# Two-layer Flamingo block: gated cross-attention and routed expert feed-forward

A Trainium2 kernel in raw Bass, and a series of changes to it. Each change is traced through the code, then its result is given.

The kernel builds one Python list, `schedule`, and the compute engines walk it in order, so they share a program order of items such as v0, k0, q0, attend, up and down. Eight PSUM tensors serve as banks: `plan` gives each fill a bank and a number, `bank_full` counts finished fills, `bank_read` counts their evacuations, and `open_bank` waits for earlier reads. ACT and DVE or Pool split some fp32 operands into hi and lo F32R parts, and `product` forms its result from three matmuls. SBUF tensors inside a closed `ExitStack` give their bytes to the tensors allocated next, so reads of the old tensor must end before the new one is written. The sync, ACT and Pool queues issue the loads, the scatters to HBM, the returns and the output stores, each counted on semaphores.

## The inputs

The reference program's inputs, by name, type and shape:

~~~text
x: float32 [8, 128, 128]
ctx_1024: float32 [8, 120, 128]
g_xattn: float32 [2]
g_ffn: float32 [2]
L0_xattn_ln_gamma: float32 [128]
L0_xattn_ln_beta: float32 [128]
L0_xattn_w_q: float32 [128, 1024]
L0_xattn_w_kv: float32 [128, 2048]
L0_xattn_w_out: float32 [1024, 128]
L0_xattn_b_out: float32 [128]
L0_xattn_gate: float32 [1]
L0_ffn_gate_w: float32 [128, 8]
L0_ffn_gate_b: float32 [8]
L0_ffn_w1: float32 [8, 128, 256]
L0_ffn_b1: float32 [8, 256]
L0_ffn_w2: float32 [8, 256, 128]
L0_ffn_b2: float32 [8, 128]
L1_xattn_Wq: float32 [128, 128]
L1_xattn_bq: float32 [128]
L1_xattn_Wk: float32 [128, 128]
L1_xattn_bk: float32 [128]
L1_xattn_Wv: float32 [128, 128]
L1_xattn_bv: float32 [128]
L1_ffn_Wr1: float32 [128, 32]
L1_ffn_br1: float32 [32]
L1_ffn_Wr2: float32 [32, 8]
L1_ffn_br2: float32 [8]
L1_ffn_Ws1: float32 [128, 512]
L1_ffn_bs1: float32 [512]
L1_ffn_Ws2: float32 [512, 128]
L1_ffn_bs2: float32 [128]
L1_ffn_We1: float32 [8, 128, 512]
L1_ffn_be1: float32 [8, 512]
L1_ffn_We2: float32 [8, 512, 128]
L1_ffn_be2: float32 [8, 128]
~~~

## The kernel

This version passes the check below. Parts that the changes do not touch are left out, as marked.

~~~python
import concourse.bass as bass
from concourse import mybir
from contextlib import ExitStack
F32 = mybir.dt.float32
F32R = mybir.dt.float32r
BF16 = mybir.dt.bfloat16
I32 = mybir.dt.int32
U32 = mybir.dt.uint32
ALU = mybir.AluOpType
ACT = mybir.ActivationFunctionType
AX = mybir.AxisListType.X
BANKS = 8
EPS = 1e-5
def flamingo_kernel(nc: bass.Bass, t, out: bass.AP):
    B, TOK, C = t["x"].shape
    SK = t["ctx_1024"].shape[1]
    INNER = t["L0_xattn_w_q"].shape[1]
    DH = 64
    H = INNER // DH
    CH = INNER // 128
    N = B * TOK
    HALF = N // 2
    HB = B // 2
    KHALF = HB * SK
    SCALE0 = float(DH) ** -0.5
    SCALE1 = float(C) ** -0.5
    E = t["L0_ffn_w1"].shape[0]
# ... lines 28 to 32 left out
    HG = 4
    GROUPS = H // HG
    STEPS = B * GROUPS
    TILES = 2 * HALF // 128 + E - 1
    TG = 4
    TGROUPS = -(-TILES // TG)
    SLOTS = TILES * 128
    PAGES = HALF // 128
    RING = 3
    CW = C + 2
    FREE = 1 + 2 * HALF
    def group_tiles(g):
        return range(TG * g, min(TG * (g + 1), TILES))
    LT, LPV, LY = 3, 4, 7
    X0, X0N = "x", "x normed"
    schedule = []
    def expert_units(p):
        return [(1, p, e) for e in range(E)]
    def route_items(n, p):
        return [("logits", n, p), ("top", n, p), ("hot", n, p), ("weights", n, p), ("wT", n, p), ("b2", n, p)]
    def tile_items(lag=2):
        for j in range(TILES + lag):
            if j < TILES:
                if j % TG == TG - 2 and j // TG + 1 < TGROUPS:
                    schedule.append(("gT", j // TG + 1))
                schedule.append(("upt", j))
            if j >= lag:
                schedule.append(("dnt", j - lag))
    def norm_items(n, p):
        return [("stats", n, p), ("xhat", n, p), ("xT", n, p)]
    AHEAD = 7
# ... lines 64 to 68 left out
    def add_units(mine, between):
        rest = list(between)
        def some():
            if rest:
                schedule.extend(rest.pop(0))
        for n, p, e in mine:
            u = unit_at[(n, p, e)]
            schedule.extend(("up", n, p, e, c) for c in range(chunks_of[n]))
            some()
            if u:
                schedule.append(("down", *units[u - 1]))
            some()
        return rest
    def parts_of(unit):
        return [("part", *unit, i) for i in range(HB)]
    def add_second_units(mine, between, last, into_last):
        rest = list(between)
        summed = []
        def some():
            if rest:
                schedule.extend(rest.pop(0))
        for unit in mine:
            schedule.extend(("up", *unit, c) for c in range(0, HC1 // 2))
            if last is not None and last[0] == 1:
                schedule.append(("down", *last))
                last = None
            schedule.extend(summed)
            some()
            schedule.extend(("up", *unit, c) for c in range(HC1 // 2, HC1))
            some()
            if last is not None:
# ... lines 100 to 104 left out
            last = unit
        schedule.extend(parts_of(last)[0:HB // 2])
        schedule.extend(summed)
        schedule.extend(into_last)
        schedule.extend(parts_of(last)[HB // 2:])
        schedule.append(("down", *last))
        return rest
    def one_by_one(items):
        return [[item] for item in items]
    schedule += [("ctxT", 0), ("split", "w_v", 0), ("split", "w_v", 1), ("ctxT", 1)]
    schedule += [("v0", 0, 0), ("v0", 0, 1), ("stats", X0, 0), ("v0", 1, 0), ("v0", 1, 1)]
    schedule += [("split", "w_k", 0), ("xhat", X0, 0), ("stats", X0, 1), ("v0", 2, 0), ("v0", 2, 1)]
    schedule += [("stats", X0N, 0), ("split", "w_k", 1), ("xhat", X0, 1), ("v0", 3, 0), ("v0", 3, 1)]
    schedule += [("cols",), ("xhat", X0N, 0), ("stats", X0N, 1), ("v0", 4, 0), ("v0", 4, 1)]
    schedule += [("split", "w_q", 0), ("xhat", X0N, 1), ("split", "w_q", 1)]
    schedule += [("v0", b, p) for b in range(5, B) for p in range(2)]
    for c in range(CH):
        schedule += [("k0", c, p) for p in range(2)]
        schedule += {3: [("xT", 0, 0)], 4: [("xT", 0, 1)], 7: [("xbias", 0)]}.get(c, [])
    schedule += [("q0", c, 0) for c in range(CH)]
    late_queries = ((0, 1, 2, 3), (4, 5, 6, 7))
    for i, chunks in enumerate(late_queries):
        schedule.append(("attend", i))
        schedule += [("q0", c, 1) for c in chunks]
    first_done = HB * GROUPS - 1 + LY + 1
    early = first_done - 5
    ahead = {early: ("stats", 1, (0, HB // 2)), early + 1: ("xhat", 1, (0, HB // 2))}
    spaced = dict(zip((0, 1, 4, 7, 8, 9, 10, 12), [("stats", 1, (HB // 2, HB)), ("xhat", 1, (HB // 2, HB)),
                                                   ("xT", 1, 0), *route_items(1, 0)[:-1]]))
    tail = expert_units(0)[:3]
    for i in range(len(late_queries), STEPS + LY):
        schedule.append(("attend", i))
        if 4 <= i < 4 + 2 * E and i % 2 == 0:
            schedule.append(("split", "w1", (i - 4) // 2))
        if i in ahead:
            schedule.append(ahead[i])
        if i - first_done in spaced:
            schedule.append(spaced[i - first_done])
        if i in (STEPS, STEPS + 2, STEPS + 4):
            add_units([tail.pop(0)], [])
    n_tail = 3 - len(tail)
    def with_gaps(items, after):
        return [part for item in items for part in ([[item], []] if item[0] in after else [[item]])]
    attend1 = {p: with_gaps(norm_items(2, p) + [("q1", p), ("s1", p), ("s1exp", p), ("pT1", p), ("o1", p)], ("xhat",))
               for p in range(2)}
    into_ff1 = [[("stats", 3, 0)], [("xhat", 3, 0)], [], [], [("xT", 3, 0)], [("r1", 0)],
                [("xbias", 3, 0), ("logits", 3, 0), ("lexp", 3, 0)]]
    splits = [("split", "we1", i) for i in range(E + 1)]
    rest = add_units(expert_units(0)[n_tail:], [[("stats", 1, 1), ("b2", 1, 0)]] + one_by_one(
        [("xhat", 1, 1), ("k1", 0), ("xT", 1, 1), ("logits", 1, 1), ("top", 1, 1), ("v1", 0),
         ("hot", 1, 1), ("weights", 1, 1), ("k1", 1), ("v1", 1), ("wT", 1, 1), ("b2", 1, 1)]))
    chain = [[]] + attend1[0] + into_ff1
    chain = [(rest[k] if k < len(rest) else []) + items for k, items in enumerate(chain)]
    chain = [splits[k:k + 1] + items for k, items in enumerate(chain)]
    chain[0] = [("consts",)] + chain[0]
    rest = add_units(expert_units(1), chain)
# ... lines 161 to 175 left out
    def by_scalar(item):
        return item[0] == "v0" or item[2] == 1 or (item[0] == "q0" and item[1] % 2 == 1)
    def part_key(item):
        _, n, p, e, i = item
        return ("down2" if (n, p, e) == units[-1] and i >= HB // 2 else "down", n, p, e)
    fill_at = {}
    fills_of_bank = [0] * BANKS
    def plan(key, bank):
        fill_at[key] = (bank, fills_of_bank[bank])
        fills_of_bank[bank] += 1
    FILLS = ("ctxT", "cols", "v0", "k0", "xT", "q0", "logits", "wT", "b2", "k1", "v1", "q1", "s1", "pT1", "o1",
             "r1", "up", "rank", "bias", "gT", "upt")
    S0_BANKS = (0, 1, 5, 7)
    turn = downs = 0
    step = -1
    for item in schedule:
        if item[0] in FILLS and 0 <= step < STEPS + LY - 1:
            spare = (4, 6) if item[0] == "q0" else (0, 1) if item[0] == "up" else (6,)
            plan(item, spare[turn % len(spare)])
            turn += 1
        elif item[0] in FILLS:
            plan(item, turn % 6)
            turn += 1
        elif item[0] == "dnt" or (item[0] == "down" and item[1] == 1):
            plan(item, 6 + downs % 2)
            downs += 1
        elif item[0] == "part" and (item[4] == 0 or item[1:] == (*units[-1], HB // 2)):
            plan(part_key(item), 6 + downs % 2)
            downs += 1
        elif item[0] == "attend":
            i = step = item[1]
            if i < STEPS and i % 2 == 0:
                plan(("s0", i), S0_BANKS[i % 4])
                plan(("s0", i + 1), S0_BANKS[i % 4 + 1])
            if 0 <= i - LT < STEPS:
                plan(("pT0", i - LT), 2 + i % 2)
            if 0 <= i - LPV < STEPS and (i - LPV) % 2:
                plan(("o0", i - LPV), 4)
            if 0 <= i - LY < STEPS and (i - LY) % GROUPS == GROUPS - 1:
                plan(("y0", (i - LY) // GROUPS), 6)
    with ExitStack() as ctx:
        def sb(name, shape, dt=F32):
            return ctx.enter_context(nc.sbuf_tensor(f"{name}_sb", shape, dt))
        def sem(name):
            return ctx.enter_context(nc.semaphore(name))
        bank = [ctx.enter_context(nc.psum_tensor(f"bank{i}", [128, 512], F32)) for i in range(BANKS)]
        bank_full = [sem(f"bank_full{i}") for i in range(BANKS)]
        bank_read = [sem(f"bank_read{i}") for i in range(BANKS)]
        def ps(key):
            return bank[fill_at[key][0]]
        def full(key):
            return bank_full[fill_at[key][0]]
        def read(key):
            return bank_read[fill_at[key][0]]
        def wait_full(eng, key):
            b, n = fill_at[key]
            eng.wait_ge(bank_full[b], n + 1)
        def wait_read(eng, key):
            b, n = fill_at[key]
            eng.wait_ge(bank_read[b], n + 1)
        def open_bank(eng, key):
            b, n = fill_at[key]
            if n:
                eng.wait_ge(bank_read[b], n)
            return bank[b]
        x = sb("x", [128, B, C])
        ctx_tok = sb("ctx_tok", [SK, B, C])
        ctxT = sb("ctxT", [C, B * SK])
        xnT_hi, xnT_lo = sb("xnT_hi", [C, N], F32R), sb("xnT_lo", [C, N], F32R)
        xhat_wide = sb("xhat", [128, B, CW])
        xhat = xhat_wide[:, :, 0:C]
        xnT = sb("xnT", [C, N])
        w_q = sb("w_q", [C, INNER])
        w_kv = sb("w_kv", [C, 2 * INNER])
        w_out = sb("w_out", [128, CH, C])
        w1 = sb("w1", [C, E, HID0])
        w2 = sb("w2", [128, E, HC0, C])
        we2 = sb("we2", [128, E + 1, HC1, C])
        wqkv1 = sb("wqkv1", [C, 3, C])
        gate_w = sb("gate_w", [C, E])
        wr1 = sb("wr1", [C, R1])
        wr2 = sb("wr2", [R1, E])
        b2_0 = sb("b2_0", [E, C])
        b2_1 = sb("b2_1", [E, C])
        ROW_B1, ROW_BE1, ROW_BS1 = 0, E * HC0, E * HC0 + E * HC1
        ROW_G = ROW_BS1 + HC1
        ROWS = ROW_G + 5
        col_rows_all = sb("col_rows", [128, CW])
        col_rows, zero_rows = col_rows_all[0:ROWS, 0:128], col_rows_all[64:128]
        cols = sb("cols", [128, ROWS])
        GAMMA, BETA, BQ, BK, BR1 = range(ROW_G, ROW_G + 5)
        b_out_row = sb("b_out_row", [128, C])
        bv_row = sb("bv_row", [SK, C])
# ... lines 269 to 278 left out
        mv = sb("mv", [128, B, 2])
        veps = sb("veps", [128, B])
        rstd = sb("rstd", [128, B])
        logits = sb("logits", [128, B, E])
        probs = sb("probs", [128, B, E])
        small = sb("small", [128, B])
        small2 = sb("small2", [128, B])
        psum1 = sb("psum1", [128, B])
        top = sb("top", [128, B, 8])
        top_at = sb("top_at", [128, B, 8], U32)
        top_atf = sb("top_atf", [128, B, 8])
        topw = sb("topw", [128, B, 2])
        wts = sb("wts", [128, B, E])
        wtsT = ctx_tok[0:E, :, :].rearrange("p b c -> p (b c)")
        with ExitStack() as turn1:
            def sb1(name, shape, dt=F32):
                return turn1.enter_context(nc.sbuf_tensor(f"{name}_sb", shape, dt))
            ctxT_hi, ctxT_lo = sb1("ctxT_hi", [C, B * SK], F32R), sb1("ctxT_lo", [C, B * SK], F32R)
        with ExitStack() as turn1:
            w1_hi, w1_lo = sb1("w1_hi", [C, E, HID0], F32R), sb1("w1_lo", [C, E, HID0], F32R)
        w1_after = sb("w1_after", [C, 2 * E * HID0])
        with ExitStack() as turn1:
            w_q_hi, w_q_lo = sb1("w_q_hi", [C, INNER], F32R), sb1("w_q_lo", [C, INNER], F32R)
        hot = sb("hot", [128, 2, B, E])
        hotw = sb("hotw", [128, 2, HB, E])
        pT0_all = sb("pT0", [128, 2, HG, 128])
        pT0_own = pT0_all[0:SK]
        p0_ring = sb("p0", [128, 4, HG, SK])
        negmax = sb("negmax", [128, 2, HG])
        sum0 = sb("sum0", [128, 2, HG])
        recip0 = sb("recip0", [128, 2, HG])
        p0 = [p0_ring[:, (i + 2) % 4] for i in range(4)]
        with ExitStack() as turn1:
            w_v_hi, w_v_lo = sb1("w_v_hi", [C, INNER], F32R), sb1("w_v_lo", [C, INNER], F32R)
            w_k_hi, w_k_lo = sb1("w_k_hi", [C, INNER], F32R), sb1("w_k_lo", [C, INNER], F32R)
        with ExitStack() as turn1:
            qT = sb1("qT", [128, CH, N])
            kT = sb1("kT", [128, CH, B * SK])
            v0 = sb1("v0", [SK, B, H, DH])
        we1 = sb("we1", [C, E + 1, HID1])
        we1_hi, we1_lo = sb("we1_hi", [C, E + 1, HID1], F32R), sb("we1_lo", [C, E + 1, HID1], F32R)
        be1 = sb("be1", [E, HID1])
        before_m = sb("before_m", [128, 128], BF16)
        ones_m = sb("ones_m", [128, 128], BF16)
        lower_e = sb("lower_e", [128, E, E])
        iota_j = sb("iota_j", [128, TILES])
        iota_p = sb("iota_p", [128, 1])
        filled = sb("filled", [128, PAGES])
        sel = sb("sel", [128, HB + 1, E], BF16)
# ... lines 328 to 334 left out
        slots = sb("slots", [128, 2, HB], I32)
        targets = sb("targets", [128, TILES], I32)
        target_f = sb("target_f", [128, TILES])
        second = sb("second", [128, TILES])
        pad_f = sb("pad_f", [128, TILES])
        free_row = sb("free_row", [128, TILES])
        skipped = sb("skipped", [128, E])
        page_of = sb("page_of", [128, TILES], I32)
        page_f = sb("page_f", [128, TILES])
        past = sb("past", [128, TILES, E])
        tile_ef = sb("tile_ef", [128, TILES])
        tile_e = sb("tile_e", [128, TILES], I32)
        tile_hot = sb("tile_hot", [E, TILES])
        bias_t = sb("bias_t", [128, HC1, TILES])
        comb_w = sb("comb_w", [128, HB, 2])
        hT = sb("hT", [128, 2, HC1, HALF])
        q1T = sb("q1T", [C, N])
        k1T = sb("k1T", [C, B * SK])
        v1 = sb("v1", [SK, B, C])
        r1T = sb("r1T", [R1, N])
        p1 = p0_ring[:].rearrange("p r h k -> p (r h) k")[:, 0:B, :]
        pT1 = w_out[0:SK]
        oT = w_kv[:, :].rearrange("p (r c q) -> p r c q", r=2, q=128)
        def w1_tile(j):
            per = E * HID0 // HID1
            if j < per:
                return w1[:].rearrange("p e h -> p (e h)")[:, HID1 * j:HID1 * (j + 1)]
            if j < 2 * per:
                return w2[:].rearrange("p e k c -> p (e k c)")[:, HID1 * (j - per):HID1 * (j - per + 1)]
            return w1_after[:, HID1 * (j - 2 * per):HID1 * (j - 2 * per + 1)]
        x_rows_wide = w_kv[:, 0:TILES * CW].rearrange("p (j c) -> p j c", c=CW)
        x_rows = x_rows_wide[:, :, 0:C]
# ... lines 367 to 370 left out
        xs_hbm = nc.dram_tensor("xs_hbm", (E * HALF + 128, CW), F32).ap()
        ys_hbm = nc.dram_tensor("ys_hbm", (FREE + SLOTS, C), F32).ap()
# ... lines 373 to 375 left out
        parts = {
            "w_v": (w_kv[:, INNER:], w_v_hi[:], w_v_lo[:]),
            "w_k": (w_kv[:, 0:INNER], w_k_hi[:], w_k_lo[:]),
            "w_q": (w_q[:], w_q_hi[:], w_q_lo[:]),
            "w1": tuple(w[:].rearrange("p e h -> p (e h)") for w in (w1, w1_hi, w1_lo)),
            "we1": tuple(w[:].rearrange("p e h -> p (e h)") for w in (we1, we1_hi, we1_lo)),
        }
        loaded = {}
        for name in ("ctx_0", "ctx_1", "x", "w_v", "w_k", "w_q", "w_out", "cols", "w1", "w2", "we1", "we2", "wqkv1",
                     "router", "rows", "b_out", "gates", "be1", "xs_clear"):
            loaded[name] = sem(f"loaded_{name}")
# ... lines 387 to 423 left out
        def split_cols(name, i):
            width = HID0 if name == "w1" else 512
            return slice(width * i, width * (i + 1))
        def half_of(p):
            if isinstance(p, tuple):
                return slice(*p)
            return slice(HB * p, HB * (p + 1))
        def bcast_rows(src, rows):
            return src.rearrange("(a n) -> a n", a=1).partition_broadcast(rows)
        block = ctx.enter_context(nc.Block())
        LOAD_COUNT = {"cols": 8, "rows": 4, "gates": 3, "router": 5, "wqkv1": 3, "we1": 2, "we2": 2}
        def wait_loaded(eng, name):
            eng.wait_ge(loaded[name], 16 * LOAD_COUNT.get(name, 1))
        row = lambda v: v.rearrange("(a n) -> a n", a=1)
        @block.sync
        def _(sp):
            def load(dst, src, name):
                sp.dma_start(dst, src).then_inc(loaded[name], 16)
            load(ctx_tok[:, 0:HB], t["ctx_1024"][0:HB].rearrange("b s c -> s b c"), "ctx_0")
            load(w_kv[:, INNER:], t["L0_xattn_w_kv"][:, INNER:], "w_v")
            load(ctx_tok[:, HB:B], t["ctx_1024"][HB:B].rearrange("b s c -> s b c"), "ctx_1")
            load(x[:], t["x"].rearrange("b s c -> s b c"), "x")
            load(w_kv[:, 0:INNER], t["L0_xattn_w_kv"][:, 0:INNER], "w_k")
            load(w_q[:], t["L0_xattn_w_q"], "w_q")
            sp.wait_ge(zeroed, 1)
            load(col_rows[ROW_B1:ROW_BE1, :], t["L0_ffn_b1"].rearrange("e (k p) -> (e k) p", p=128), "cols")
            load(col_rows[ROW_BE1:ROW_BS1, :], t["L1_ffn_be1"].rearrange("e (k p) -> (e k) p", p=128), "cols")
            load(col_rows[ROW_BS1:ROW_G, :], t["L1_ffn_bs1"].rearrange("(k p) -> k p", p=128), "cols")
            load(col_rows[GAMMA:GAMMA + 1, :], row(t["L0_xattn_ln_gamma"]), "cols")
            load(col_rows[BETA:BETA + 1, :], row(t["L0_xattn_ln_beta"]), "cols")
            load(col_rows[BQ:BQ + 1, :], row(t["L1_xattn_bq"]), "cols")
            load(col_rows[BK:BK + 1, :], row(t["L1_xattn_bk"]), "cols")
            load(col_rows[BR1:BR1 + 1, 0:R1], row(t["L1_ffn_br1"]), "cols")
            load(gates[:, 0:2], bcast_rows(t["g_xattn"], 128), "gates")
            load(gates[:, 2:4], bcast_rows(t["g_ffn"], 128), "gates")
            load(gates[:, 4:5], bcast_rows(t["L0_xattn_gate"], 128), "gates")
            load(b_out_row[:], bcast_rows(t["L0_xattn_b_out"], 128), "b_out")
            load(w_out[:], t["L0_xattn_w_out"].rearrange("(k p) c -> p k c", p=128), "w_out")
            load(w1[:], t["L0_ffn_w1"].rearrange("e c h -> c e h"), "w1")
            load(w2[:], t["L0_ffn_w2"].rearrange("e (k p) c -> p e k c", p=128), "w2")
            load(we2[:, 0:E], t["L1_ffn_We2"].rearrange("e (k p) c -> p e k c", p=128), "we2")
            load(we2[:, E], t["L1_ffn_Ws2"].rearrange("(k p) c -> p k c", p=128), "we2")
            load(xs_hbm.rearrange("(j s) c -> s j c", s=64),
                 zero_rows.unsqueeze(1).broadcast_to([64, E * HALF // 64 + 2, CW]), "xs_clear")
            wait_full(sp, ("s0", STEPS - 1))
            wait_full(sp, ("o0", STEPS - 1))
            load(we1[:, 0, :], t["L1_ffn_Ws1"], "we1")
            load(we1[:, 1:], t["L1_ffn_We1"].rearrange("e c h -> c e h"), "we1")
            load(be1[:], t["L1_ffn_be1"], "be1")
            e_regs = [ctx.enter_context(sp.register(f"w1_of_tile{j}")) for j in range(TILES)]
            page_regs = [ctx.enter_context(sp.register(f"page_of_tile{j}")) for j in range(TILES)]
            sp.wait_ge(tile_e_ready, 1)
            sp.reg_load(e_regs, tile_e[0:1, :])
            sp.reg_load(page_regs, page_of[0:1, :])
            wait_read(sp, ("down", 1, 1, E - 1))
            def load_w1(js):
                for j in js:
                    e = sp.snap(e_regs[j], min_val=0, max_val=E - 1)
                    sp.dma_start(w1_tile(j), t["L1_ffn_We1"][bass.ds(e, 1), :, :].rearrange("a c h -> (a c) h")) \
                        .then_inc(w1_landed[j], 16)
            load_w1(range(0, TG))
            sp.wait_ge(scattered, 16 * 2 * HB)
            pages = xs_hbm.rearrange("(j s) c -> j s c", s=128)
            for g in range(TGROUPS):
                for j in group_tiles(g):
                    page = sp.snap(page_regs[j], min_val=0, max_val=E * PAGES)
                    sp.dma_start(x_rows_wide[:, j, :], pages[bass.ds(page, 1), :, :].rearrange("a s c -> (a s) c")) \
                        .then_inc(xs_landed[j], 16)
                load_w1(range(TG * (g + 1), min(TG * (g + 2), TILES)))
            sp.wait_ge(returned, 16 * TILES)
            for i in range(HB):
                for k in range(2):
                    at = HALF * k + 1 + 128 * i
                    sp.dma_start(y_of[:, k, i, :], ys_hbm[at:at + 128, :]).then_inc(gathered[i], 16)
            for i, b in enumerate([*range(HB, B), *range(0, HB, 2)]):
                sp.wait_ge(x_ready, i + 1 if b >= HB else HB + b + 1)
                sp.dma_start(out[b], x[:, b, :]).then_inc(stored, 16)
            sp.wait_ge(stored, 16 * B)
        @block.gpsimd
        def _(pool):
            nc.gpsimd.memset(col_rows_all[:], 0.0).then_inc(zeroed, 1)
            nc.gpsimd.memset(ident[:], 0.0).then_inc(pool_chain, 1)
            pool.wait_ge(pool_chain, 1)
            nc.gpsimd.affine_select(out=ident[:], in_=ident[:], compare_op=ALU.not_equal, fill=1.0,
                                    base=0, pattern=[[-1, 128]], channel_multiplier=1).then_inc(ident_ready, 1)
            nc.gpsimd.memset(minus_half[:], -0.5).then_inc(consts_ready, 1)
            for e in range(E):
                nc.gpsimd.memset(iota_e[:, e:e + 1], float(e)).then_inc(consts_ready, 1)
            pool.wait_ge(consts_ready, E + 1)
            def load(dst, src, name):
                pool.dma_start(dst, src).then_inc(loaded[name], 16)
            late = [
                (bv_row[:], bcast_rows(t["L1_xattn_bv"], SK), "rows"),
# ... lines 517 to 529 left out
            for item in schedule:
                if item[0] == "split":
                    splits += 1
                    if item[1] != "w_v":
                        raw, hi, lo = parts[item[1]]
                        at = split_cols(*item[1:])
                        pool.wait_ge(hi_ready, splits)
                        nc.gpsimd.tensor_tensor(lo[:, at], raw[:, at], hi[:, at].bitcast(F32), ALU.subtract) \
                            .then_inc(lo_ready_pool, 1)
                    if item == ("split", "w_q", 1):
                        for load_args in late[:4]:
                            load(*load_args)
                elif item[0] == "attend" and 0 <= item[1] - 1 < STEPS:
                    j = item[1] - 1
                    pool.wait_ge(recip_ready, j + 1)
                    nc.gpsimd.tensor_tensor(p0[j % 4], p0[j % 4], recip0[:, j % 2, :].unsqueeze(2)
                                            .broadcast_to([128, HG, SK]), ALU.mult).then_inc(probs_ready, 1)
                    if 8 <= j < len(late) + 4:
                        load(*late[j - 4])
                elif item[0] == "consts":
                    wait_full(pool, ("s0", STEPS - 1))
                    wait_full(pool, ("o0", STEPS - 1))
                    nc.gpsimd.memset(ones_m[:], 1.0).then_inc(pool_chain, 1)
                    nc.gpsimd.memset(lowers[:], 1.0).then_inc(pool_chain, 1)
                    pool.wait_ge(pool_chain, 3)
                    nc.gpsimd.affine_select(out=before_m[:], in_=ones_m[:], compare_op=ALU.is_gt, fill=0.0,
                                            base=0, pattern=[[1, 128]], channel_multiplier=-1) \
# ... lines 557 to 560 left out
                    for j in range(TILES):
                        nc.gpsimd.memset(iota_j[:, j:j + 1], float(j)).then_inc(tables_ready, 1)
                    for m in range(PAGES):
                        nc.gpsimd.memset(filled[:, m:m + 1], 128.0 * m).then_inc(tables_ready, 1)
                    nc.gpsimd.memset(sel[:, HB, :], 0.0).then_inc(tables_ready, 1)
                    for b in range(HB):
                        nc.gpsimd.iota(xhat_wide[:, HB + b, C:C + 1], [[0, 1]], base=1 + 128 * b, channel_multiplier=1,
                                       allow_small_or_imprecise_dtypes=True).then_inc(tables_ready, 1)
                    nc.gpsimd.iota(free_row[:], [[128, TILES]], base=FREE, channel_multiplier=1,
                                   allow_small_or_imprecise_dtypes=True).then_inc(tables_ready, 1)
                elif item[0] == "scatter":
                    i = item[1]
                    if i == 0:
                        pool.wait_ge(slots_ready, 1)
                        pool.wait_ge(loaded["xs_clear"], 16)
                    else:
                        pool.wait_ge(scattered, 16 * 2 * i)
                    for k in range(2):
                        pool.indirect_dma_start(
                            out=xs_hbm, out_offset=bass.IndirectOffsetOnAxis(
                                ap=slots[:, k, i:i + 1].bitcast(U32), axis=0),
                            in_=xhat_wide[:, HB + i, :], in_offset=None).then_inc(scattered, 16)
                elif item[0] == "dnt":
                    j = item[1]
                    pool.wait_ge(targets_ready, j // TG + 1)
                    wait_read(pool, item)
                    pool.indirect_dma_start(
                        out=ys_hbm, out_offset=bass.IndirectOffsetOnAxis(
                            ap=targets[:, j:j + 1].bitcast(U32), axis=0),
                        in_=x_rows[:, j, :], in_offset=None).then_inc(returned, 16)
                elif item[0] == "stats":
                    p = item[2]
                    bs = half_of(p)
                    norms += 1
                    pool.wait_ge(var_ready, norms)
                    nc.gpsimd.tensor_tensor(rstd[:, bs], veps[:, bs], minus_half[:, bs], ALU.pow) \
                        .then_inc(rstd_ready, 1)
        @block.scalar
        def _(act):
            def copy_out(key, dst, src):
                wait_full(act, key)
                nc.scalar.copy(dst, src).then_inc(read(key), 1)
            shifted = biases1 = 0
            gates_done = False
            for item in schedule:
                kind = item[0]
                if kind == "split":
                    name, i = item[1:]
                    raw, hi, lo = parts[name]
                    at = split_cols(name, i)
                    wait_loaded(act, name)
                    nc.scalar.copy(hi[:, at], raw[:, at]).then_inc(hi_ready, 1)
                elif kind == "v0":
                    _, b, p = item
                    copy_out(item, v0[:, b, H // 2 * p:H // 2 * (p + 1), 0:DH],
                             ps(item)[0:SK, :].rearrange("p (h d) -> p h d", d=DH))
                elif kind == "k0" and item[2] == 1:
                    if not gates_done:
                        gates_done = True
                        wait_loaded(act, "gates")
                        nc.scalar.activation(tanhs[:], gates[:], ACT.Tanh).then_inc(tanh_ready, 1)
                    copy_out(item, kT[:, item[1], KHALF:2 * KHALF], ps(item)[:, 0:KHALF])
                elif kind == "q0" and by_scalar(item):
                    _, c, p = item
                    wait_full(act, item)
                    nc.scalar.mul(qT[:, c, HALF * p:HALF * (p + 1)], ps(item)[:, :], SCALE0).then_inc(read(item), 1)
                elif kind == "attend":
                    i = item[1]
                    j = i - LT
# ... lines 630 to 663 left out
                elif kind == "s1exp":
# ... lines 665 to 668 left out
                    for i, b in enumerate(range(HB * p, HB * (p + 1))):
                        nc.scalar.activation(p1[:, b, :], ps(key)[:, SK * i:SK * (i + 1)], ACT.Exp,
                                             bias=small[:, b:b + 1], accum_out=psum1[:, b:b + 1]) \
                            .then_inc(read(key) if i == HB - 1 else probs1_ready, 1)
                elif kind == "up":
                    _, n, p, e, c = item
# ... lines 675 to 699 left out
        def _(dve):
            chain = [0]
            def link(ins):
                chain[0] += 1
                ins.then_inc(dve_chain, 1)
                dve.wait_ge(dve_chain, chain[0])
            def copy_out(key, dst, src):
                wait_full(dve, key)
                nc.vector.tensor_copy(dst, src).then_inc(read(key), 1)
            def split_two(raw, hi, lo, signal):
                link(nc.vector.tensor_copy(hi, raw))
                nc.vector.tensor_tensor(lo, raw, hi.bitcast(F32), ALU.subtract).then_inc(signal, 1)
            def attend(i):
                if i < STEPS:
                    key = ("s0", i)
# ... lines 715 to 1030 left out
        def _(pe):
            def attend(i):
                if i < STEPS and i % 2 == 0:
                    b, g = i // GROUPS, i % GROUPS
                    dst = [open_bank(pe, ("s0", i)), open_bank(pe, ("s0", i + 1))]
                    for j in range(HG):
                        c = (g // 2) * HG + j
                        if b % HB == 0:
                            wait_read(pe, ("q0", c, b // HB))
                            wait_read(pe, ("k0", c, b // HB))
                        for odd in range(2):
# ... lines 1042 to 1056 left out
                if 0 <= m < STEPS and m % 2:
# ... lines 1058 to 1062 left out
                    if half == 0:
                        wait_read(pe, ("v0", b, 0))
                        wait_read(pe, ("v0", b, 1))
                    for j in range(HG):
                        for odd in range(2):
# ... lines 1068 to 1085 left out
            def first(name):
                if name not in seen:
                    seen.add(name)
                    wait_loaded(pe, name)
            def product(dst, lhsT, rhs, cols_l, cols_r):
                (lh, ll), (rh, rl) = lhsT, rhs
                nc.tensor.matmul(dst, lh[:, cols_l], rl[:, cols_r], start=True, stop=False)
                nc.tensor.matmul(dst, lh[:, cols_l], rh[:, cols_r], start=False, stop=False)
                return nc.tensor.matmul(dst, ll[:, cols_l], rh[:, cols_r], start=False, stop=True)
# ... lines 1095 to 1100 left out
            for item in schedule:
# ... lines 1102 to 1108 left out
                if kind == "part":
                    _, n, p, e, i = item
                    key = part_key(item)
                    if i == 0 or (i == HB // 2 and key[0] == "down2"):
                        open_bank(pe, key)
                        first("we2")
                        for c in range(HC1):
                            wait_read(pe, ("up", n, p, e, c))
                    for c in range(HC1):
                        last = nc.tensor.matmul(ps(key)[:, C * i:C * (i + 1)],
# ... lines 1119 to 1165 left out
                elif kind == "logits":
                    _, n, p = item
                    first("router")
                    wait_read(pe, ("xT", n, p) if n == 1 else ("r1", p))
                    src, w = (xnT, gate_w) if n == 1 else (r1T, wr2)
                    for i in range(HB):
# ... lines 1172 to 1284 left out
                elif kind == "down":
# ... lines 1286 to 1288 left out
                    for c in range(chunks):
                        wait_read(pe, ("up", n, p, e, c))
                    slot = unit_at[(n, p, e)] % 2
                    for i in range(HB):
# ... lines 1293 to 1296 left out
_OUT = ((8, 128, 128), "float32")
def kernel(**inputs):
# ... lines 1299 to 1304 left out
    for name, value in inputs.items():
        a = _np.ascontiguousarray(value)
        arrays[f"in_{name}"] = a
        tensors[name] = nc.dram_tensor(f"in_{name}", a.shape, _mybir.dt.from_np(a.dtype),
                                       kind="ExternalInput").ap()
    out = nc.dram_tensor("out_0", _OUT[0], _mybir.dt.from_np(_np.dtype(_OUT[1])), kind="ExternalOutput").ap()
# ... lines 1311 to 1314 left out
~~~

## The check

Each version is built for the chip and then run in the instruction-level simulator with its race detector on. The run must end, and the outputs must be finite and agree with the reference within bounds. A version can fail by a data race (a PSUM bank conflict among them), a semaphore race, a deadlock, NaN or inf, wrong values, a read of memory that it has not written, or a refusal by the build. The simulator fills memory that was never written with NaN and refuses most reads of bytes that still belong to an earlier tile.

## Change 1, to the kernel above

~~~diff
--- before.py
+++ after.py
@@ -117,23 +117,25 @@
     schedule += [("stats", X0N, 0), ("split", "w_k", 1), ("xhat", X0, 1), ("v0", 3, 0), ("v0", 3, 1)]
     schedule += [("cols",), ("xhat", X0N, 0), ("stats", X0N, 1), ("v0", 4, 0), ("v0", 4, 1)]
     schedule += [("split", "w_q", 0), ("xhat", X0N, 1), ("split", "w_q", 1)]
-    schedule += [("v0", b, p) for b in range(5, B) for p in range(2)]
+    late_values = [("v0", b, p) for b in range(5, B) for p in range(2)]
     for c in range(CH):
         schedule += [("k0", c, p) for p in range(2)]
         schedule += {3: [("xT", 0, 0)], 4: [("xT", 0, 1)], 7: [("xbias", 0)]}.get(c, [])
     schedule += [("q0", c, 0) for c in range(CH)]
-    late_queries = ((0, 1, 2, 3), (4, 5, 6, 7))
-    for i, chunks in enumerate(late_queries):
-        schedule.append(("attend", i))
-        schedule += [("q0", c, 1) for c in chunks]
+    for c in range(CH):
+        schedule += [("attend", c), ("q0", c, 1)]
+        if c >= 4 and c % 2 == 0:
+            schedule.append(("split", "w1", (c - 4) // 2))
     first_done = HB * GROUPS - 1 + LY + 1
     early = first_done - 5
     ahead = {early: ("stats", 1, (0, HB // 2)), early + 1: ("xhat", 1, (0, HB // 2))}
     spaced = dict(zip((0, 1, 4, 7, 8, 9, 10, 12), [("stats", 1, (HB // 2, HB)), ("xhat", 1, (HB // 2, HB)),
                                                    ("xT", 1, 0), *route_items(1, 0)[:-1]]))
     tail = expert_units(0)[:3]
-    for i in range(len(late_queries), STEPS + LY):
+    for i in range(CH, STEPS + LY):
         schedule.append(("attend", i))
+        if late_values:
+            schedule.append(late_values.pop(0))
         if 4 <= i < 4 + 2 * E and i % 2 == 0:
             schedule.append(("split", "w1", (i - 4) // 2))
         if i in ahead:
@@ -190,7 +192,7 @@
     step = -1
     for item in schedule:
         if item[0] in FILLS and 0 <= step < STEPS + LY - 1:
-            spare = (4, 6) if item[0] == "q0" else (0, 1) if item[0] == "up" else (6,)
+            spare = (4, 6) if item[0] in ("q0", "v0") else (0, 1) if item[0] == "up" else (6,)
             plan(item, spare[turn % len(spare)])
             turn += 1
         elif item[0] in FILLS:
@@ -250,6 +252,11 @@
         w_out = sb("w_out", [128, CH, C])
         w1 = sb("w1", [C, E, HID0])
         w2 = sb("w2", [128, E, HC0, C])
+        with ExitStack() as turn1:
+            def sb1(name, shape, dt=F32):
+                return turn1.enter_context(nc.sbuf_tensor(f"{name}_sb", shape, dt))
+            w_q_hi, w_q_lo = sb1("w_q_hi", [C, INNER], F32R), sb1("w_q_lo", [C, INNER], F32R)
+            w_v_hi, w_v_lo = sb1("w_v_hi", [C, INNER], F32R), sb1("w_v_lo", [C, INNER], F32R)
         we2 = sb("we2", [128, E + 1, HC1, C])
         wqkv1 = sb("wqkv1", [C, 3, C])
         gate_w = sb("gate_w", [C, E])
@@ -291,14 +298,8 @@
         wts = sb("wts", [128, B, E])
         wtsT = ctx_tok[0:E, :, :].rearrange("p b c -> p (b c)")
         with ExitStack() as turn1:
-            def sb1(name, shape, dt=F32):
-                return turn1.enter_context(nc.sbuf_tensor(f"{name}_sb", shape, dt))
-            ctxT_hi, ctxT_lo = sb1("ctxT_hi", [C, B * SK], F32R), sb1("ctxT_lo", [C, B * SK], F32R)
-        with ExitStack() as turn1:
             w1_hi, w1_lo = sb1("w1_hi", [C, E, HID0], F32R), sb1("w1_lo", [C, E, HID0], F32R)
         w1_after = sb("w1_after", [C, 2 * E * HID0])
-        with ExitStack() as turn1:
-            w_q_hi, w_q_lo = sb1("w_q_hi", [C, INNER], F32R), sb1("w_q_lo", [C, INNER], F32R)
         hot = sb("hot", [128, 2, B, E])
         hotw = sb("hotw", [128, 2, HB, E])
         pT0_all = sb("pT0", [128, 2, HG, 128])
@@ -309,7 +310,6 @@
         recip0 = sb("recip0", [128, 2, HG])
         p0 = [p0_ring[:, (i + 2) % 4] for i in range(4)]
         with ExitStack() as turn1:
-            w_v_hi, w_v_lo = sb1("w_v_hi", [C, INNER], F32R), sb1("w_v_lo", [C, INNER], F32R)
             w_k_hi, w_k_lo = sb1("w_k_hi", [C, INNER], F32R), sb1("w_k_lo", [C, INNER], F32R)
         with ExitStack() as turn1:
             qT = sb1("qT", [128, CH, N])
@@ -347,6 +347,8 @@
         tile_hot = sb("tile_hot", [E, TILES])
         bias_t = sb("bias_t", [128, HC1, TILES])
         comb_w = sb("comb_w", [128, HB, 2])
+        with ExitStack() as turn1:
+            ctxT_hi, ctxT_lo = sb1("ctxT_hi", [C, B * SK], F32R), sb1("ctxT_lo", [C, B * SK], F32R)
         hT = sb("hT", [128, 2, HC1, HALF])
         q1T = sb("q1T", [C, N])
         k1T = sb("k1T", [C, B * SK])
@@ -461,6 +463,8 @@
             load(w_out[:], t["L0_xattn_w_out"].rearrange("(k p) c -> p k c", p=128), "w_out")
             load(w1[:], t["L0_ffn_w1"].rearrange("e c h -> c e h"), "w1")
             load(w2[:], t["L0_ffn_w2"].rearrange("e (k p) c -> p e k c", p=128), "w2")
+            wait_full(sp, ("q0", CH - 1, 1))
+            wait_full(sp, ("v0", B - 1, 1))
             load(we2[:, 0:E], t["L1_ffn_We2"].rearrange("e (k p) c -> p e k c", p=128), "we2")
             load(we2[:, E], t["L1_ffn_Ws2"].rearrange("(k p) c -> p k c", p=128), "we2")
             load(xs_hbm.rearrange("(j s) c -> s j c", s=64),
~~~

The change interleaves the second-half q0 chunks and the late v0 products with the attend steps, and moves w_q_hi, w_q_lo, w_v_hi and w_v_lo ahead of we2 and ctxT_hi and ctxT_lo ahead of hT. Two things are to be checked: whether the we2 loads follow every read of the splits beneath them, and whether ctxT_hi and ctxT_lo share no bytes with anything written before their last read.

On the sync queue the we2 loads stand behind `wait_full(sp, ("q0", CH - 1, 1))` and `wait_full(sp, ("v0", B - 1, 1))`. These name the last of 16 q0 fills and the last of 16 v0 fills, and the Trainium skill's TensorE page states that matmuls complete in program order. Every product that reads w_q_hi, w_q_lo, w_v_hi or w_v_lo is therefore over before we2 is written.

The scope of qT, kT and v0 closes before we1 is allocated, so we1 and its successors reuse that scope's bytes: 32768 per partition of qT, then kT, then 32768 of v0. ctxT_hi and ctxT_lo now stand in this run, after comb_w. They must live from the ctxT split to ("v0", 7, 1), which follows attend 13.

Within that span all three tensors are written, v0 first: ACT's `copy_out` fills v0 from ("v0", 0, 0) on, while later v0 and k0 products still read ctxT_hi. Whichever of the three lies beneath ctxT_hi, a later product reads bytes that now belong to that tensor, and v0 is the first that can be met.

Verdict: it reads memory that it has not written, or goes out of bounds.

Result: the version read memory that it had not written, or went out of bounds.

~~~text
RuntimeError: Attempt to read data for sbuf tensor ctxT_hi_sb (id: 104) accessed memory that's potentially conflicting with
  - v0_sb (line 257, 
~~~

## Change 2, to the kernel above

~~~diff
--- before.py
+++ after.py
@@ -117,23 +117,25 @@
     schedule += [("stats", X0N, 0), ("split", "w_k", 1), ("xhat", X0, 1), ("v0", 3, 0), ("v0", 3, 1)]
     schedule += [("cols",), ("xhat", X0N, 0), ("stats", X0N, 1), ("v0", 4, 0), ("v0", 4, 1)]
     schedule += [("split", "w_q", 0), ("xhat", X0N, 1), ("split", "w_q", 1)]
-    schedule += [("v0", b, p) for b in range(5, B) for p in range(2)]
+    late_values = [("v0", b, p) for b in range(5, B) for p in range(2)]
     for c in range(CH):
         schedule += [("k0", c, p) for p in range(2)]
         schedule += {3: [("xT", 0, 0)], 4: [("xT", 0, 1)], 7: [("xbias", 0)]}.get(c, [])
     schedule += [("q0", c, 0) for c in range(CH)]
-    late_queries = ((0, 1, 2, 3), (4, 5, 6, 7))
-    for i, chunks in enumerate(late_queries):
-        schedule.append(("attend", i))
-        schedule += [("q0", c, 1) for c in chunks]
+    for c in range(CH):
+        schedule += [("attend", c), ("q0", c, 1)]
+        if c >= 4 and c % 2 == 0:
+            schedule.append(("split", "w1", (c - 4) // 2))
     first_done = HB * GROUPS - 1 + LY + 1
     early = first_done - 5
     ahead = {early: ("stats", 1, (0, HB // 2)), early + 1: ("xhat", 1, (0, HB // 2))}
     spaced = dict(zip((0, 1, 4, 7, 8, 9, 10, 12), [("stats", 1, (HB // 2, HB)), ("xhat", 1, (HB // 2, HB)),
                                                    ("xT", 1, 0), *route_items(1, 0)[:-1]]))
     tail = expert_units(0)[:3]
-    for i in range(len(late_queries), STEPS + LY):
+    for i in range(CH, STEPS + LY):
         schedule.append(("attend", i))
+        if late_values:
+            schedule.append(late_values.pop(0))
         if 4 <= i < 4 + 2 * E and i % 2 == 0:
             schedule.append(("split", "w1", (i - 4) // 2))
         if i in ahead:
@@ -190,7 +192,7 @@
     step = -1
     for item in schedule:
         if item[0] in FILLS and 0 <= step < STEPS + LY - 1:
-            spare = (4, 6) if item[0] == "q0" else (0, 1) if item[0] == "up" else (6,)
+            spare = (4, 6) if item[0] in ("q0", "v0") else (0, 1) if item[0] == "up" else (6,)
             plan(item, spare[turn % len(spare)])
             turn += 1
         elif item[0] in FILLS:
@@ -250,6 +252,11 @@
         w_out = sb("w_out", [128, CH, C])
         w1 = sb("w1", [C, E, HID0])
         w2 = sb("w2", [128, E, HC0, C])
+        with ExitStack() as turn1:
+            def sb1(name, shape, dt=F32):
+                return turn1.enter_context(nc.sbuf_tensor(f"{name}_sb", shape, dt))
+            w_q_hi, w_q_lo = sb1("w_q_hi", [C, INNER], F32R), sb1("w_q_lo", [C, INNER], F32R)
+            w_v_hi, w_v_lo = sb1("w_v_hi", [C, INNER], F32R), sb1("w_v_lo", [C, INNER], F32R)
         we2 = sb("we2", [128, E + 1, HC1, C])
         wqkv1 = sb("wqkv1", [C, 3, C])
         gate_w = sb("gate_w", [C, E])
@@ -291,14 +298,10 @@
         wts = sb("wts", [128, B, E])
         wtsT = ctx_tok[0:E, :, :].rearrange("p b c -> p (b c)")
         with ExitStack() as turn1:
-            def sb1(name, shape, dt=F32):
-                return turn1.enter_context(nc.sbuf_tensor(f"{name}_sb", shape, dt))
             ctxT_hi, ctxT_lo = sb1("ctxT_hi", [C, B * SK], F32R), sb1("ctxT_lo", [C, B * SK], F32R)
         with ExitStack() as turn1:
             w1_hi, w1_lo = sb1("w1_hi", [C, E, HID0], F32R), sb1("w1_lo", [C, E, HID0], F32R)
         w1_after = sb("w1_after", [C, 2 * E * HID0])
-        with ExitStack() as turn1:
-            w_q_hi, w_q_lo = sb1("w_q_hi", [C, INNER], F32R), sb1("w_q_lo", [C, INNER], F32R)
         hot = sb("hot", [128, 2, B, E])
         hotw = sb("hotw", [128, 2, HB, E])
         pT0_all = sb("pT0", [128, 2, HG, 128])
@@ -309,7 +312,6 @@
         recip0 = sb("recip0", [128, 2, HG])
         p0 = [p0_ring[:, (i + 2) % 4] for i in range(4)]
         with ExitStack() as turn1:
-            w_v_hi, w_v_lo = sb1("w_v_hi", [C, INNER], F32R), sb1("w_v_lo", [C, INNER], F32R)
             w_k_hi, w_k_lo = sb1("w_k_hi", [C, INNER], F32R), sb1("w_k_lo", [C, INNER], F32R)
         with ExitStack() as turn1:
             qT = sb1("qT", [128, CH, N])
@@ -461,6 +463,8 @@
             load(w_out[:], t["L0_xattn_w_out"].rearrange("(k p) c -> p k c", p=128), "w_out")
             load(w1[:], t["L0_ffn_w1"].rearrange("e c h -> c e h"), "w1")
             load(w2[:], t["L0_ffn_w2"].rearrange("e (k p) c -> p e k c", p=128), "w2")
+            wait_full(sp, ("q0", CH - 1, 1))
+            wait_full(sp, ("v0", B - 1, 1))
             load(we2[:, 0:E], t["L1_ffn_We2"].rearrange("e (k p) c -> p e k c", p=128), "we2")
             load(we2[:, E], t["L1_ffn_Ws2"].rearrange("(k p) c -> p k c", p=128), "we2")
             load(xs_hbm.rearrange("(j s) c -> s j c", s=64),
~~~

The change interleaves the second-half q0 chunks and the late v0 products with the attend steps, and moves w_q_hi, w_q_lo, w_v_hi and w_v_lo onto we2's bytes. Two things are to be checked: whether ctxT_hi and ctxT_lo are last read before the w1 splits write w1_hi and w1_lo, and whether the added wait_full calls hold the we2 loads until the old contents are read.

ctxT_hi opens one scope and w1_hi opens the next, allocated where the first closed, so both start at the same byte. The schedule places ("split", "w1", 0) after ("q0", 4, 1), while the six late v0 items follow attends 8 to 13. In ACT's split branch the only wait is `wait_loaded(act, name)`; then `nc.scalar.copy(hi[:, at], raw[:, at])` writes the first HID0 words of w1_hi.

ACT is strict FIFO, and its multiplications for ("q0", 6, 1) and ("q0", 7, 1) come after that copy. Those two fills occupy banks 4 and 6, one each, and a late v0 goes to one of these banks, where `open_bank` counts their reads. So the w1 split has overwritten the start of ctxT_hi before ("v0", 5, 0) can run, but that product reads only columns 600 to 719, which this split does not reach. ACT meets ("split", "w1", 2), which writes words 512 to 767, ahead of its copy of ("o0", 5), and ("v0", 5, 1) takes that fill's bank, so it reads columns 600 to 719 of ctxT_hi after the split has written there.

The wait_full calls name the last q0 and last v0 fills, and matmuls complete in program order, so the we2 loads are held. They do nothing for ctxT_hi, whose late reads meet w1_hi's bytes.

Verdict: it reads memory that it has not written, or goes out of bounds.

Result: the version read memory that it had not written, or went out of bounds.

~~~text
RuntimeError: Attempt to read data for sbuf tensor ctxT_hi_sb (id: 56) accessed memory that's potentially conflicting with
  - w1_hi_sb (line 257, 
~~~

## Change 3, to the kernel above

~~~diff
--- before.py
+++ after.py
@@ -117,23 +117,25 @@
     schedule += [("stats", X0N, 0), ("split", "w_k", 1), ("xhat", X0, 1), ("v0", 3, 0), ("v0", 3, 1)]
     schedule += [("cols",), ("xhat", X0N, 0), ("stats", X0N, 1), ("v0", 4, 0), ("v0", 4, 1)]
     schedule += [("split", "w_q", 0), ("xhat", X0N, 1), ("split", "w_q", 1)]
-    schedule += [("v0", b, p) for b in range(5, B) for p in range(2)]
+    late_values = [("v0", b, p) for b in range(5, B) for p in range(2)]
     for c in range(CH):
         schedule += [("k0", c, p) for p in range(2)]
         schedule += {3: [("xT", 0, 0)], 4: [("xT", 0, 1)], 7: [("xbias", 0)]}.get(c, [])
     schedule += [("q0", c, 0) for c in range(CH)]
-    late_queries = ((0, 1, 2, 3), (4, 5, 6, 7))
-    for i, chunks in enumerate(late_queries):
-        schedule.append(("attend", i))
-        schedule += [("q0", c, 1) for c in chunks]
+    for c in range(CH):
+        schedule += [("attend", c), ("q0", c, 1)]
+        if c >= 4 and c % 2 == 0:
+            schedule.append(("split", "w1", (c - 4) // 2))
     first_done = HB * GROUPS - 1 + LY + 1
     early = first_done - 5
     ahead = {early: ("stats", 1, (0, HB // 2)), early + 1: ("xhat", 1, (0, HB // 2))}
     spaced = dict(zip((0, 1, 4, 7, 8, 9, 10, 12), [("stats", 1, (HB // 2, HB)), ("xhat", 1, (HB // 2, HB)),
                                                    ("xT", 1, 0), *route_items(1, 0)[:-1]]))
     tail = expert_units(0)[:3]
-    for i in range(len(late_queries), STEPS + LY):
+    for i in range(CH, STEPS + LY):
         schedule.append(("attend", i))
+        if i >= 14 and i % 2 == 0 and late_values:
+            schedule.append(late_values.pop(0))
         if 4 <= i < 4 + 2 * E and i % 2 == 0:
             schedule.append(("split", "w1", (i - 4) // 2))
         if i in ahead:
@@ -190,7 +192,7 @@
     step = -1
     for item in schedule:
         if item[0] in FILLS and 0 <= step < STEPS + LY - 1:
-            spare = (4, 6) if item[0] == "q0" else (0, 1) if item[0] == "up" else (6,)
+            spare = (4, 6) if item[0] in ("q0", "v0") else (0, 1) if item[0] == "up" else (6,)
             plan(item, spare[turn % len(spare)])
             turn += 1
         elif item[0] in FILLS:
@@ -249,7 +251,14 @@
         w_kv = sb("w_kv", [C, 2 * INNER])
         w_out = sb("w_out", [128, CH, C])
         w1 = sb("w1", [C, E, HID0])
+        with ExitStack() as turn1:
+            def sb1(name, shape, dt=F32):
+                return turn1.enter_context(nc.sbuf_tensor(f"{name}_sb", shape, dt))
+            ctxT_hi, ctxT_lo = sb1("ctxT_hi", [C, B * SK], F32R), sb1("ctxT_lo", [C, B * SK], F32R)
         w2 = sb("w2", [128, E, HC0, C])
+        with ExitStack() as turn1:
+            w_q_hi, w_q_lo = sb1("w_q_hi", [C, INNER], F32R), sb1("w_q_lo", [C, INNER], F32R)
+            w_v_hi, w_v_lo = sb1("w_v_hi", [C, INNER], F32R), sb1("w_v_lo", [C, INNER], F32R)
         we2 = sb("we2", [128, E + 1, HC1, C])
         wqkv1 = sb("wqkv1", [C, 3, C])
         gate_w = sb("gate_w", [C, E])
@@ -291,14 +300,8 @@
         wts = sb("wts", [128, B, E])
         wtsT = ctx_tok[0:E, :, :].rearrange("p b c -> p (b c)")
         with ExitStack() as turn1:
-            def sb1(name, shape, dt=F32):
-                return turn1.enter_context(nc.sbuf_tensor(f"{name}_sb", shape, dt))
-            ctxT_hi, ctxT_lo = sb1("ctxT_hi", [C, B * SK], F32R), sb1("ctxT_lo", [C, B * SK], F32R)
-        with ExitStack() as turn1:
             w1_hi, w1_lo = sb1("w1_hi", [C, E, HID0], F32R), sb1("w1_lo", [C, E, HID0], F32R)
         w1_after = sb("w1_after", [C, 2 * E * HID0])
-        with ExitStack() as turn1:
-            w_q_hi, w_q_lo = sb1("w_q_hi", [C, INNER], F32R), sb1("w_q_lo", [C, INNER], F32R)
         hot = sb("hot", [128, 2, B, E])
         hotw = sb("hotw", [128, 2, HB, E])
         pT0_all = sb("pT0", [128, 2, HG, 128])
@@ -309,7 +312,6 @@
         recip0 = sb("recip0", [128, 2, HG])
         p0 = [p0_ring[:, (i + 2) % 4] for i in range(4)]
         with ExitStack() as turn1:
-            w_v_hi, w_v_lo = sb1("w_v_hi", [C, INNER], F32R), sb1("w_v_lo", [C, INNER], F32R)
             w_k_hi, w_k_lo = sb1("w_k_hi", [C, INNER], F32R), sb1("w_k_lo", [C, INNER], F32R)
         with ExitStack() as turn1:
             qT = sb1("qT", [128, CH, N])
~~~

The change spreads the late q0 and v0 products over the attend steps, with v0 on banks 4 and 6, and places ctxT_hi and ctxT_lo over w2 and the w_q and w_v splits over we2. Two things are to be checked: whether fills of banks 4 and 6 never wait on reads that need later PE work, and whether the w2 and we2 loads follow the last reads of those splits.

q0 and v0 items inside the attend steps take banks 4 and 6 by `turn`. `plan` numbers the fills of a bank in schedule order, and `open_bank` waits only for reads of lower-numbered fills, so no fill there names a later one.

On the sync queue the one wait ahead of the w2 load is `sp.wait_ge(zeroed, 1)`, which Pool meets with its first memset. The scope of ctxT_hi and ctxT_lo closes just before `w2 = sb("w2", [128, E, HC0, C])`, so w2 starts on ctxT_hi's first byte. DVE writes a hi part and reads it back to form the lo part, as `split_two` does, and the v0 products then read both until ("v0", 7, 1) after attend 24.

The Trainium skill's DMA page says that DMA engines do not wait on semaphores; a wait must stand on the issuing sequencer, and none there counts a read of ctxT_hi. The w2 write can land before DVE's subtraction has read it. The we2 loads lie equally unheld over the w_q and w_v splits, but w2 is issued before them.

Verdict: it fails with a data race.

Result: the version failed with a data race.

~~~text
RaceCondition: Single-core race (core 0)
WRITE(w2_sb) without proper synchronization with prior op READ(ctxT_hi_sb) which is DVE instruction #3, but this WRITE is only synchronized with DVE instructions through #0. The current op is SDMA packets on HWDGE queue of SP (qSPDynamicHW) engines 0,1,2,3,4,5,6,7,8,9,10,11,12,13,14,15 (#20 on engine 0).
Prior Instruction I-1330 : DVE TensorTensor wait:S[dve_chain]>=1 out=[dt.float32r@ctxT_lo_sb_set:[[960, 128], [1, 480]]] in=[dt.float32@ctxT_sb_set:[[960, 128], [1, 480]], dt.float32@ctxT_hi_sb_set:[[960, 128], [1, 480]]] op=AluOpType.subtract  update:S[ctx_split]++1
[cut]
~~~

## Change 4, to the kernel above

~~~diff
--- before.py
+++ after.py
@@ -117,23 +117,25 @@
     schedule += [("stats", X0N, 0), ("split", "w_k", 1), ("xhat", X0, 1), ("v0", 3, 0), ("v0", 3, 1)]
     schedule += [("cols",), ("xhat", X0N, 0), ("stats", X0N, 1), ("v0", 4, 0), ("v0", 4, 1)]
     schedule += [("split", "w_q", 0), ("xhat", X0N, 1), ("split", "w_q", 1)]
-    schedule += [("v0", b, p) for b in range(5, B) for p in range(2)]
+    late_values = [("v0", b, p) for b in range(5, B) for p in range(2)]
     for c in range(CH):
         schedule += [("k0", c, p) for p in range(2)]
         schedule += {3: [("xT", 0, 0)], 4: [("xT", 0, 1)], 7: [("xbias", 0)]}.get(c, [])
     schedule += [("q0", c, 0) for c in range(CH)]
-    late_queries = ((0, 1, 2, 3), (4, 5, 6, 7))
-    for i, chunks in enumerate(late_queries):
-        schedule.append(("attend", i))
-        schedule += [("q0", c, 1) for c in chunks]
+    for c in range(CH):
+        schedule += [("attend", c), ("q0", c, 1)]
+        if c >= 4 and c % 2 == 0:
+            schedule.append(("split", "w1", (c - 4) // 2))
     first_done = HB * GROUPS - 1 + LY + 1
     early = first_done - 5
     ahead = {early: ("stats", 1, (0, HB // 2)), early + 1: ("xhat", 1, (0, HB // 2))}
     spaced = dict(zip((0, 1, 4, 7, 8, 9, 10, 12), [("stats", 1, (HB // 2, HB)), ("xhat", 1, (HB // 2, HB)),
                                                    ("xT", 1, 0), *route_items(1, 0)[:-1]]))
     tail = expert_units(0)[:3]
-    for i in range(len(late_queries), STEPS + LY):
+    for i in range(CH, STEPS + LY):
         schedule.append(("attend", i))
+        if i >= 14 and i % 2 == 0 and late_values:
+            schedule.append(late_values.pop(0))
         if 4 <= i < 4 + 2 * E and i % 2 == 0:
             schedule.append(("split", "w1", (i - 4) // 2))
         if i in ahead:
@@ -249,7 +251,14 @@
         w_kv = sb("w_kv", [C, 2 * INNER])
         w_out = sb("w_out", [128, CH, C])
         w1 = sb("w1", [C, E, HID0])
+        with ExitStack() as turn1:
+            def sb1(name, shape, dt=F32):
+                return turn1.enter_context(nc.sbuf_tensor(f"{name}_sb", shape, dt))
+            ctxT_hi, ctxT_lo = sb1("ctxT_hi", [C, B * SK], F32R), sb1("ctxT_lo", [C, B * SK], F32R)
         w2 = sb("w2", [128, E, HC0, C])
+        with ExitStack() as turn1:
+            w_q_hi, w_q_lo = sb1("w_q_hi", [C, INNER], F32R), sb1("w_q_lo", [C, INNER], F32R)
+            w_v_hi, w_v_lo = sb1("w_v_hi", [C, INNER], F32R), sb1("w_v_lo", [C, INNER], F32R)
         we2 = sb("we2", [128, E + 1, HC1, C])
         wqkv1 = sb("wqkv1", [C, 3, C])
         gate_w = sb("gate_w", [C, E])
@@ -291,14 +300,8 @@
         wts = sb("wts", [128, B, E])
         wtsT = ctx_tok[0:E, :, :].rearrange("p b c -> p (b c)")
         with ExitStack() as turn1:
-            def sb1(name, shape, dt=F32):
-                return turn1.enter_context(nc.sbuf_tensor(f"{name}_sb", shape, dt))
-            ctxT_hi, ctxT_lo = sb1("ctxT_hi", [C, B * SK], F32R), sb1("ctxT_lo", [C, B * SK], F32R)
-        with ExitStack() as turn1:
             w1_hi, w1_lo = sb1("w1_hi", [C, E, HID0], F32R), sb1("w1_lo", [C, E, HID0], F32R)
         w1_after = sb("w1_after", [C, 2 * E * HID0])
-        with ExitStack() as turn1:
-            w_q_hi, w_q_lo = sb1("w_q_hi", [C, INNER], F32R), sb1("w_q_lo", [C, INNER], F32R)
         hot = sb("hot", [128, 2, B, E])
         hotw = sb("hotw", [128, 2, HB, E])
         pT0_all = sb("pT0", [128, 2, HG, 128])
@@ -309,7 +312,6 @@
         recip0 = sb("recip0", [128, 2, HG])
         p0 = [p0_ring[:, (i + 2) % 4] for i in range(4)]
         with ExitStack() as turn1:
-            w_v_hi, w_v_lo = sb1("w_v_hi", [C, INNER], F32R), sb1("w_v_lo", [C, INNER], F32R)
             w_k_hi, w_k_lo = sb1("w_k_hi", [C, INNER], F32R), sb1("w_k_lo", [C, INNER], F32R)
         with ExitStack() as turn1:
             qT = sb1("qT", [128, CH, N])
@@ -460,6 +462,8 @@
             load(b_out_row[:], bcast_rows(t["L0_xattn_b_out"], 128), "b_out")
             load(w_out[:], t["L0_xattn_w_out"].rearrange("(k p) c -> p k c", p=128), "w_out")
             load(w1[:], t["L0_ffn_w1"].rearrange("e c h -> c e h"), "w1")
+            wait_full(sp, ("q0", CH - 1, 1))
+            wait_full(sp, ("v0", B - 1, 1))
             load(w2[:], t["L0_ffn_w2"].rearrange("e (k p) c -> p e k c", p=128), "w2")
             load(we2[:, 0:E], t["L1_ffn_We2"].rearrange("e (k p) c -> p e k c", p=128), "we2")
             load(we2[:, E], t["L1_ffn_Ws2"].rearrange("(k p) c -> p k c", p=128), "we2")
~~~

The change spreads the late q0 and v0 products over the attend steps, places ctxT_hi and ctxT_lo over w2 and the w_q and w_v splits over we2, and adds two wait_full calls before the w2 load. Two things are to be checked: whether those waits cover every read of the overlaid splits, and whether each late v0 passes through bank 6 before its o0 without a circular wait.

The late v0 items stand after attends 14, 16, 18, 20, 22 and 24, so ("v0", 7, 1) follows every q0, k0 and other v0 product in `schedule`. The Trainium skill's TensorE page states that matmuls complete in program order, so `wait_full(sp, ("v0", B - 1, 1))` means that PE's reads of ctxT, w_q and w_v parts are over. The reads that make the lo parts precede the products that use them as `ll` or `rl`. Sync issues the w2 and we2 loads only after both waits. w_out, w1 and cols are loaded ahead of them, and the first up item stands at attend 32, so the delayed loads feed nothing the waits need.

All six late v0 fills take bank 6. The y0 fills planned there at attends 14, 18 and 22 belong to batches 1, 2 and 3, whose v0 was copied before the loop. ACT empties each late v0 after waiting on that fill alone. The o0 fills for batches 5, 6 and 7 begin at attends 25, 29 and 33, whereas their second v0 halves stand at 16, 20 and 24. None of these waits runs back to a later fill.

Verdict: it passes the check.

Result: the version passed the check.

## Change 5, on top of change 4

~~~diff
--- before.py
+++ after.py
@@ -117,7 +117,7 @@
     schedule += [("stats", X0N, 0), ("split", "w_k", 1), ("xhat", X0, 1), ("v0", 3, 0), ("v0", 3, 1)]
     schedule += [("cols",), ("xhat", X0N, 0), ("stats", X0N, 1), ("v0", 4, 0), ("v0", 4, 1)]
     schedule += [("split", "w_q", 0), ("xhat", X0N, 1), ("split", "w_q", 1)]
-    late_values = [("v0", b, p) for b in range(5, B) for p in range(2)]
+    schedule += [("v0", b, p) for b in range(5, B) for p in range(2)]
     for c in range(CH):
         schedule += [("k0", c, p) for p in range(2)]
         schedule += {3: [("xT", 0, 0)], 4: [("xT", 0, 1)], 7: [("xbias", 0)]}.get(c, [])
@@ -134,8 +134,6 @@
     tail = expert_units(0)[:3]
     for i in range(CH, STEPS + LY):
         schedule.append(("attend", i))
-        if i >= 14 and i % 2 == 0 and late_values:
-            schedule.append(late_values.pop(0))
         if 4 <= i < 4 + 2 * E and i % 2 == 0:
             schedule.append(("split", "w1", (i - 4) // 2))
         if i in ahead:
@@ -251,14 +249,11 @@
         w_kv = sb("w_kv", [C, 2 * INNER])
         w_out = sb("w_out", [128, CH, C])
         w1 = sb("w1", [C, E, HID0])
+        w2 = sb("w2", [128, E, HC0, C])
         with ExitStack() as turn1:
             def sb1(name, shape, dt=F32):
                 return turn1.enter_context(nc.sbuf_tensor(f"{name}_sb", shape, dt))
-            ctxT_hi, ctxT_lo = sb1("ctxT_hi", [C, B * SK], F32R), sb1("ctxT_lo", [C, B * SK], F32R)
-        w2 = sb("w2", [128, E, HC0, C])
-        with ExitStack() as turn1:
             w_q_hi, w_q_lo = sb1("w_q_hi", [C, INNER], F32R), sb1("w_q_lo", [C, INNER], F32R)
-            w_v_hi, w_v_lo = sb1("w_v_hi", [C, INNER], F32R), sb1("w_v_lo", [C, INNER], F32R)
         we2 = sb("we2", [128, E + 1, HC1, C])
         wqkv1 = sb("wqkv1", [C, 3, C])
         gate_w = sb("gate_w", [C, E])
@@ -300,6 +295,10 @@
         wts = sb("wts", [128, B, E])
         wtsT = ctx_tok[0:E, :, :].rearrange("p b c -> p (b c)")
         with ExitStack() as turn1:
+            def sb1(name, shape, dt=F32):
+                return turn1.enter_context(nc.sbuf_tensor(f"{name}_sb", shape, dt))
+            ctxT_hi, ctxT_lo = sb1("ctxT_hi", [C, B * SK], F32R), sb1("ctxT_lo", [C, B * SK], F32R)
+        with ExitStack() as turn1:
             w1_hi, w1_lo = sb1("w1_hi", [C, E, HID0], F32R), sb1("w1_lo", [C, E, HID0], F32R)
         w1_after = sb("w1_after", [C, 2 * E * HID0])
         hot = sb("hot", [128, 2, B, E])
@@ -312,6 +311,7 @@
         recip0 = sb("recip0", [128, 2, HG])
         p0 = [p0_ring[:, (i + 2) % 4] for i in range(4)]
         with ExitStack() as turn1:
+            w_v_hi, w_v_lo = sb1("w_v_hi", [C, INNER], F32R), sb1("w_v_lo", [C, INNER], F32R)
             w_k_hi, w_k_lo = sb1("w_k_hi", [C, INNER], F32R), sb1("w_k_lo", [C, INNER], F32R)
         with ExitStack() as turn1:
             qT = sb1("qT", [128, CH, N])
@@ -462,9 +462,8 @@
             load(b_out_row[:], bcast_rows(t["L0_xattn_b_out"], 128), "b_out")
             load(w_out[:], t["L0_xattn_w_out"].rearrange("(k p) c -> p k c", p=128), "w_out")
             load(w1[:], t["L0_ffn_w1"].rearrange("e c h -> c e h"), "w1")
+            load(w2[:], t["L0_ffn_w2"].rearrange("e (k p) c -> p e k c", p=128), "w2")
             wait_full(sp, ("q0", CH - 1, 1))
-            wait_full(sp, ("v0", B - 1, 1))
-            load(w2[:], t["L0_ffn_w2"].rearrange("e (k p) c -> p e k c", p=128), "w2")
             load(we2[:, 0:E], t["L1_ffn_We2"].rearrange("e (k p) c -> p e k c", p=128), "we2")
             load(we2[:, E], t["L1_ffn_Ws2"].rearrange("(k p) c -> p k c", p=128), "we2")
             load(xs_hbm.rearrange("(j s) c -> s j c", s=64),
~~~

The change returns the late v0 products to before the k0 loop, restores the earlier places of ctxT_hi, ctxT_lo, w_v_hi and w_v_lo, and leaves only w_q_hi and w_q_lo over we2. Two things are to be checked: whether the remaining wait_full on q0 covers every read of the bytes we2's loads overwrite, and whether ctxT_hi and ctxT_lo are last read before the w1 splits write there.

w_q_hi and w_q_lo take 4096 bytes each per partition, beginning where we2 begins. PE reads them in 16 q0 products, eight for p = 0 and then one after each of attends 0 to 7, so ("q0", 7, 1) is the last. Pool's read of w_q_hi makes the lo part that `product` takes as an operand, so it precedes them. The Trainium skill's TensorE page has matmuls complete in program order; `wait_full(sp, ("q0", CH - 1, 1))` therefore stands after every such read and ahead of both we2 loads. The w2 load has no split beneath it now.

ctxT_hi and ctxT_lo give their bytes to the scope of w1_hi and w1_lo. All 16 v0 items and all 16 k0 items precede the attends, and ("k0", 7, 1) is the last of them. ACT evacuates that fill after `wait_full`, then reaches ("split", "w1", 0) behind ("q0", 4, 1); its queue is strict FIFO, so the copy into w1_hi follows those products. Pool writes the first w1_lo columns only once `hi_ready` reaches 7, after that copy. Both reuses are ordered.

Verdict: it passes the check.

Result: the version passed the check.
